# A change to a kernel

A Trainium2 kernel in raw Bass. Each change is traced through the code before it is run; then its result is given, and at the end why.

## The inputs

From the reference program:

~~~python
kernel_name = 'mk_early_fusion_d2_tok_img512_r4_1bf166'
~~~

The reference program's inputs, by name, type and shape:

~~~text
x: float32 [32, 3, 96, 96]
txt: float32 [32, 77, 128]
L0_tok_W_main: float32 [64, 768]
L0_tok_b_main: float32 [64]
L0_tok_W_sx: float32 [16, 768]
L0_tok_b_sx: float32 [16]
L0_tok_W_sy: float32 [16, 768]
L0_tok_b_sy: float32 [16]
L0_tok_ln_g: float32 [128]
L0_tok_ln_b: float32 [128]
L0_attn_qkv1_w: float32 [128, 384]
L0_attn_qkv2_w: float32 [128, 384]
L0_attn_proj_w: float32 [128, 128]
L0_attn_conv1_w: float32 [16, 6]
L0_attn_conv1_b: float32 [16]
L0_attn_conv2_w: float32 [4, 16]
L0_attn_conv2_b: float32 [4]
L0_attn_chain_logit: float32 []
L0_ffn_Wg: float32 [128, 8]
L0_ffn_W1: float32 [8, 128, 256]
L0_ffn_b1: float32 [8, 256]
L0_ffn_W2: float32 [8, 256, 128]
L0_ffn_b2: float32 [8, 128]
L1_attn_Wq: float32 [128, 128]
L1_attn_bq: float32 [128]
L1_attn_Wk: float32 [128, 128]
L1_attn_bk: float32 [128]
L1_attn_Wv: float32 [128, 128]
L1_attn_bv: float32 [128]
L1_attn_Wo: float32 [128, 128]
L1_attn_bo: float32 [128]
L1_attn_rel_k: float32 [137, 16]
L1_attn_rel_v: float32 [137, 16]
L1_ffn_router_w: float32 [128, 8]
L1_ffn_router_b: float32 [8]
L1_ffn_Wi: float32 [8, 128, 512]
L1_ffn_Wh: float32 [8, 128, 512]
L1_ffn_b: float32 [8, 512]
L1_ffn_Wo: float32 [8, 128, 128]
L1_ffn_bo: float32 [8, 128]
~~~

## The kernel

This version passes the check below. Parts that the changes do not touch are left out, as marked.

~~~python
from contextlib import ExitStack, contextmanager
import numpy as np
import concourse.bass as bass
from concourse import mybir
F32 = mybir.dt.float32
F16 = mybir.dt.float16
ALU = mybir.AluOpType
ACT = mybir.ActivationFunctionType
AX_X = mybir.AxisListType.X
B = 32
NT = 36
TX = 77
N = NT + TX
D = 128
H = 8
DK = D // H
LN_EPS = 1e-5
BANK = 512
HB = 4
class Steps:
    def __init__(self, engine, sem, loop=0, per=0):
        self.engine, self.sem, self.base, self.per, self.n = engine, sem, loop * per, per, 0
    def done(self, instruction):
        instruction.then_inc(self.sem, 1)
        self.n += 1
        self.engine.wait_ge(self.sem, self.base + self.n)
    def close(self):
        assert self.n == self.per, (self.n, self.per)
class Phase:
# ... lines 30 to 37 left out
    def sb(self, name, shape, dtype=F32):
        return self.ctx.enter_context(self.nc.sbuf_tensor(f"{self.name}_{name}", shape, dtype))
    def sem(self, name):
        self.sems.append(self.nc.alloc_semaphore(f"{self.name}_{name}"))
        return self.sems[-1]
    def block(self):
        return self.nc.Block()
# ... lines 45 to 65 left out
def tokenize(nc, h, ps, ident, eps, dram):
    CW = 14
    with Phase(nc, "tok") as ph:
# ... lines 69 to 72 left out
        bias = ph.sb("bias", [D, 1])
# ... lines 74 to 78 left out
        loads, txt_in, out_ready, tokT_ready, rows_ready = (ph.sem(s) for s in (
            "loads", "txt_in", "out_ready", "tokT_ready", "rows_ready"))
        var_ready, std_ready, stats_done, dve_step = (ph.sem(s) for s in (
            "var_ready", "std_ready", "stats_done", "dve_step"))
        weights_in = ph.sem("weights_in")
        IB = [11, 11, 10]
        with ph.block() as block:
            @block.sync
            def _(sp):
                sp.dma_start(wv[:], dram["tok_wv"]).then_inc(weights_in, 16)
                sp.dma_start(xv[:], dram["x_v"]).then_inc(loads, 16)
                sp.dma_start(wh[:], dram["tok_wh"]).then_inc(weights_in, 16)
                sp.dma_start(xh[:], dram["x_h"]).then_inc(loads, 16)
                sp.dma_start(bias[:], dram["tok_bias"]).then_inc(weights_in, 16)
                sp.dma_start(gain[:], dram["tok_gain"].partition_broadcast(NT)).then_inc(weights_in, 16)
                sp.dma_start(shift[:], dram["tok_shift"].partition_broadcast(NT)).then_inc(weights_in, 16)
                sp.dma_start(h[NT:N, :, :], dram["txt"].rearrange("b t d -> t b d")).then_inc(txt_in, 16)
                sp.wait_ge(txt_in, 16)
            @block.tensor
            def _(pe):
                pe.wait_ge(weights_in, 80)
                pe.wait_ge(loads, 32)
                b0 = 0
                for k, nb in enumerate(IB):
                    out = ps[:, k, 0:nb * NT]
                    for p in range(4):
                        for c in range(3):
                            pe.matmul(out, wv[:, p, c, :], xv[:, c, 6 * b0:6 * (b0 + nb), p:p + 11:2],
                                      start=(p == 0 and c == 0), stop=False)
                    for p in range(4):
                        for c in range(3):
                            last = pe.matmul(out, wh[:, p, c, :], xh[:, c, b0:b0 + nb, p:p + 11:2, :],
                                             start=False, stop=(p == 3 and c == 2))
                    last.then_inc(out_ready, 1)
                    b0 += nb
                pe.wait_ge(tokT_ready, 3)
                for b in range(B):
                    tr = pe.transpose(ps[0:NT, b // 4, (b % 4) * D:(b % 4 + 1) * D], tokT[:, b * NT:(b + 1) * NT], ident[:])
                    if b % 4 == 3:
                        tr.then_inc(rows_ready, 1)
            @block.scalar
            def _(act):
                b0 = 0
                for k, nb in enumerate(IB):
                    act.wait_ge(out_ready, k + 1)
                    act.activation(tokT[:, b0 * NT:(b0 + nb) * NT], ps[:, k, 0:nb * NT], ACT.Identity,
                                   bias=bias[:]).then_inc(tokT_ready, 1)
                    b0 += nb
                act.wait_ge(var_ready, 1)
                act.activation(t["std"][:], t["var"][:], ACT.Sqrt, bias=eps[0:NT]).then_inc(std_ready, 1)
            @block.vector
            def _(dve):
                steps = Steps(dve, dve_step)
                for k in range(8):
                    dve.wait_ge(rows_ready, k + 1)
                    steps.done(dve.tensor_copy(tok[:, 4 * k:4 * k + 4, :],
                                               ps[0:NT, k, :].rearrange("p (b d) -> p b d", d=D)))
                ln_statistics(dve, steps, tok, NT, t, var_ready, std_ready, stats_done)
                wide = [NT, B, D]
                steps.done(dve.tensor_tensor(tok[:], tok[:], t["mean"][:].unsqueeze(2).broadcast_to(wide), ALU.subtract))
# ... lines 139 to 147 stand in the diff
        with ph.block() as block:
            @block.vector
            def _(dve):
                steps = Steps(dve, dve_step)
                ln_statistics(dve, steps, h, N, t, var_ready, std_ready, stats_done)
                for b in range(B):
                    dve.tensor_scalar(hn[:, b, :], h[:, b, :], t["mean"][:, b:b + 1], t["rstd"][:, b:b + 1],
                                      ALU.subtract, ALU.mult).then_inc(rows_ready, 1)
            @block.tensor
            def _(pe):
                for b in range(B):
                    pe.wait_ge(rows_ready, b + 1)
                    tr = pe.transpose(ps[:, b // 4, (b % 4) * N:(b % 4 + 1) * N], hn[:, b, :], ident[0:N, 0:N])
                    if b % 4 == 3:
                        tr.then_inc(turned, 1)
            @block.scalar
            def _(act):
                act.wait_ge(var_ready, 1)
                act.activation(t["std"][:], t["var"][:], ACT.Sqrt, bias=eps[0:N]).then_inc(std_ready, 1)
                for k in range(B // 4):
                    act.wait_ge(turned, k + 1)
                    act.activation(hT[:, 4 * k:4 * k + 4, :], ps[:, k, 0:4 * N].rearrange("p (b n) -> p b n", n=N),
                                   ACT.Copy).then_inc(moved, 1)
                act.wait_ge(moved, B // 4)
def signal(engine, instruction, sem, count):
    instruction.then_inc(sem, 1)
    engine.wait_ge(sem, count)
def after(engine, sem, count):
    if count > 0:
        engine.wait_ge(sem, count)
def logic_attention(nc, h, hT, ps, ident, dram):
    W = H * N
    R, G, C = 16, 7, 6
    RING, SAVED = 8, 5
    UNITS, STEPS, PAIRS = 15, 8, 4
    HALF = HB * N
    CA, CB, GA, X, Y = 0, 2, 4, 6, 7
    SCORED = (1, 3, 4, 6)
    maps = nc.dram_tensor("la_maps", (SAVED, N, C, W), F32, kind="Internal").ap()
    with Phase(nc, "la") as ph:
        sb = ph.sb
# ... lines 189 to 193 left out
        b1, b2, w_chain = sb("b1", [128, 1]), sb("b2", [128, 1]), sb("w_chain", [N, 1])
        one, tiny = sb("one", [128, 1]), sb("tiny", [128, 1])
        w1, w2 = sb("w1", [128, 4, 16]), sb("w2", [128, 4, 4, 2])
        q, k = sb("q", [128, 2, 2 * N]), sb("k", [128, 2 * N])
        V1, V2 = sb("V1", [N, 5, D]), sb("V2", [N, D])
        P, PT = sb("P", [N, 2, 2, W]), sb("PT", [N, 2, W])
        S, ST = sb("S", [N, 4, 2, W]), sb("ST", [N, 2, W])
        Cr, Cl = sb("Cr", [N, 3, W]), sb("Cl", [N, W])
        pairs, left = sb("pairs", [128, RING, W]), sb("left", [32, 2, W])
        hid, opened = sb("hid", [128, 4, 2, HALF]), sb("opened", [128, 2, 2, HALF])
        gate = sb("gate", [N, 4, W])
# ... lines 205 to 207 left out
        top, total, inv = sb("top", [N, 2, H]), sb("total", [N, 2 * H]), sb("inv", [N, 2 * H])
# ... lines 209 to 214 left out
        s = {n: ph.sem(n) for n in names}
        ring = [ph.sem(f"ring{i}") for i in range(RING)]
        left_in = [ph.sem(f"left_in{i}") for i in range(2)]
        S_saved, ln_saved = ([ph.sem(f"{n}{i}") for i in range(2)] for n in ("S_saved", "ln_saved"))
        gates_in = [ph.sem(f"gates_in{i}") for i in range(2)]
# ... lines 220 to 230 left out
        def banks(bank, parts=N):
# ... lines 232 to 242 left out
        with ph.block() as block:
            @block.sync
            def _(sp):
                for tile, name in loads:
                    sp.dma_start(tile[:], dram[name]).then_inc(s["consts_in"], 16)
                sp.dma_start(w_chain[:], dram["la_chain"].partition_broadcast(N)).then_inc(s["consts_in"], 16)
# ... lines 249 to 309 left out
            def _(pool):
                pool.memset(pairs[:], 0.0).then_inc(s["zeroed"], 1)
                pool.memset(left[:], 0.0).then_inc(s["zeroed"], 1)
                for p in PERIODS:
                    m, c, f, z = p - 1, p, p + 2, p + 3
                    if ok(f):
                        pool.wait_ge(s["inv_ready"], f + 1)
                        for i in range(2):
                            x = by_head(P[:, f % 2, i])
                            pool.tensor_tensor(x, x, per_head(inv[:, i * H:(i + 1) * H]), ALU.mult).then_inc(s["P_ready"], 1)
                    if ok(c):
                        after(pool, s["soft_ready"], c)
                        pool.tensor_tensor(diff[:], S[:, c % 4, 1], S[:, c % 4, 0], ALU.subtract).then_inc(s["diff_ready"], 1)
                    if ok(m):
                        pool.wait_ge(s["mix_step"], 5 * m + 3)
                        pool.tensor_tensor(soft[:], soft[:], Cr[:, m % 3], ALU.add).then_inc(s["two_terms"], 1)
                    if ok(z):
                        for i in range(2):
                            pool.wait_ge(s["top_ready"], 2 * z + i + 1)
                            if i == 0:
                                after(pool, s["prod_made"], 2 * (z - 1))
                            pool.tensor_tensor(by_head(P[:, z % 2, i]), by_head(S[:, z % 4, i]), per_head(top[:, i]),
                                               ALU.subtract).then_inc(s["shifted"], 1)
                    if ok(m):
                        pool.wait_ge(s["E_inv"], m + 1)
                        x = by_head(mix[:, m % 2])
                        pool.tensor_tensor(x, x, per_head(mix_inv[:]), ALU.mult).then_inc(s["E_ready"], 1)
            @block.tensor
            def _(pe):
                def conv(c, g):
# ... lines 340 to 344 left out
                    for i in range(4 if g < G else 1):
# ... lines 346 to 351 left out
                        rows = slice(32 * i, 32 * i + 32)
# ... lines 353 to 550 left out
            def _(dve):
                def sums(f):
# ... lines 553 to 556 left out
                    dve.reciprocal(inv[:], total[:]).then_inc(s["inv_ready"], 1)
# ... lines 558 to 646 left out
                def add_output(e):
                    dve.wait_ge(s["out_made"], e + 1)
                    dve.tensor_tensor(h[:, e, :], ps[0:N, Y, 256:256 + D], h[:, e, :], ALU.add).then_inc(s["added"], 1)
# ... lines 650 to 653 left out
                dve.wait_ge(s["consts_in"], ALL_IN)
# ... lines 655 to 661 left out
                for p in PERIODS:
# ... lines 663 to 677 left out
                        straight_scores(z, 1)
                    if ok(c):
                        absolute(c)
                    if ok(f):
                        turned_softmax(f)
                        values(f)
                    if ok(m):
                        mix_total_of(m)
                    if ok(e):
                        turned_mix(e)
                    if ok(f):
                        transported(f)
                    if ok(e):
                        attended(e)
                    if ok(p + 4):
# ... lines 693 to 727 stand in the diff
                pe.wait_ge(s["gate_ready"], 1)
                for k in range(2):
# ... lines 730 to 781 stand in the diff
                dve.tensor_tensor(gate[:], scores, peak[:].unsqueeze(2).broadcast_to(wide), ALU.subtract).then_inc(s["shifted"], 1)
# ... lines 783 to 789 stand in the diff
                for k in range(2):
                    for r in range(TOP // 8):
                        steps.done(dve.max(best[:, k, r, :], left[:, k, :]))
                        steps.done(dve.match_replace(left[:, k, :], best[:, k, r, :], left[:, k, :], -1.0))
                    steps.done(dve.max(best[:, k, TOP // 8, :], left[:, k, :]))
                    last = best[:, k, TOP // 8, TOP % 8 - 1:TOP % 8]
                    steps.done(dve.tensor_scalar(above[:, k, :], rows[:, k, :], last, None, ALU.is_gt))
                    steps.done(dve.tensor_scalar(equal[:, k, :], rows[:, k, :], last, None, ALU.is_equal))
                    steps.done(dve.tensor_reduce(room[:, k:k + 1], above[:, k, :], AX_X, ALU.add))
                    steps.done(dve.tensor_scalar(room[:, k:k + 1], room[:, k:k + 1], -1.0, float(TOP), ALU.mult, ALU.add))
                    steps.done(dve.tensor_tensor_scan(rank[:, k, :], ones[:], equal[:, k, :], 0.0, ALU.mult, ALU.add))
# ... lines 801 to 822 stand in the diff
    SCALE_COLS = 2
    G4 = -(-N // 4)
    CHUNK = 8
    CHUNKS = -(-N // CHUNK)
    HALVES = ((0, 16), (16, G4))
    Q4 = 4
    with Phase(nc, "ra") as ph:
        sb = ph.sb
        weights = sb("weights", [N, H, B, N])
        q_room = sb("q_room", [128, 2 * B * N])
        k_room = sb("k_room", [128, 4 * G4 * B])
        V = sb("V", [N, B, D])
        w_q, w_k, w_v, w_out = (sb(n, [D, D]) for n in ("w_q", "w_k", "w_v", "w_out"))
        b_q, b_k, b_v, b_out = sb("b_q", [D, 1]), sb("b_k", [D, 1]), sb("b_v", [N, D]), sb("b_out", [N, D])
        rel_k, q_scale, q_bias = sb("rel_k", [D, J]), sb("q_scale", [D, 2]), sb("q_bias", [D, 2])
        half_mask = sb("half_mask", [D, 2])
        top, total, inv = sb("top", [N, 2, H]), sb("total", [N, 2, H]), sb("inv", [N, 2, H])
# ... lines 840 to 851 left out
        s = {n: ph.sem(n) for n in names}
        loads = [(w_q, "ra_w_q"), (w_k, "ra_w_k"), (w_v, "ra_w_v"), (w_out, "ra_w_out"), (b_q, "ra_b_q"), (b_k, "ra_b_k"),
                 (rel_k, "ra_rel_k"), (q_scale, "ra_q_scale"), (half_mask, "ra_half_mask")]
        rows = [(b_v, "ra_b_v"), (b_out, "ra_b_out")]
# ... lines 856 to 862 left out
        with ph.block() as block:
            @block.sync
            def _(sp):
                for tile, name in loads:
                    sp.dma_start(tile[:], dram[name]).then_inc(s["consts_in"], 16)
                for tile, name in rows:
                    sp.dma_start(tile[:], dram[name].partition_broadcast(N)).then_inc(s["consts_in"], 16)
                sp.wait_ge(s["scores_made"], B)
                for part in (slice(0, N - 1), slice(N - 1, N)):
                    sp.dma_start(rel_v[part], dram["ra_rel_v"][part]).then_inc(s["tables_in"], 16)
                sp.dma_start(pick, dram["ra_pick"]).then_inc(s["tables_in"], 16)
            @block.gpsimd
            def _(pool):
                pool.wait_ge(s["consts_in"], ALL_IN)
                pool.tensor_tensor(h[:], h[:], b_out[:].unsqueeze(1).broadcast_to([N, B, D]), ALU.add).then_inc(s["bias_added"], 1)
                for b in range(B):
                    pool.wait_ge(s["inv_ready"], b + 1)
                    zb = by_head(z[:, b % 4])
                    pool.tensor_tensor(zb, zb, inv[:, b % 2].unsqueeze(2).broadcast_to([N, H, N]), ALU.mult).then_inc(s["normed"], 1)
            @block.tensor
            def _(pe):
                def project(c):
# ... lines 885 to 887 left out
                    bank, images = 3 * (c % 2), hT[:, Q4 * c:Q4 * c + Q4, :].rearrange("p b n -> p (b n)")
                    pe.matmul(ps[:, bank, 0:Q4 * N], w_q[:], images, start=True, stop=True).then_inc(s["q_made"], 1)
                    pe.matmul(ps[:, bank + 1, 0:Q4 * N], w_k[:], images, start=True, stop=True)
                    for i in range(Q4):
                        mm = pe.matmul(ps[0:N, bank + 2, i * D:(i + 1) * D], hT[:, Q4 * c + i, :], w_v[:], start=True, stop=True)
                    mm.then_inc(s["kv_made"], 1)
                def far_scores(u):
# ... lines 895 to 897 left out
                    for i, at in enumerate(queries(u)):
                        for j in range(4):
                            rows4 = slice(32 * j, 32 * j + 32)
                            mm = pe.matmul(ps[0:N, 4 * (u % 2) + j, i * 64:(i + 1) * 64], rel_k[rows4, N - 1 - at:J - at],
                                           q[rows4, :, :, at], start=True, stop=True)
                    mm.then_inc(s["far_made"], 1)
                def scores(b):
                    if b >= 1:
                        pe.wait_ge(s["shifted"], b)
# ... lines 907 to 911 left out
                    for t in range(2):
                        for j in range(4):
                            mm = pe.matmul(ps[0:N, j, t * N:(t + 1) * N], weights[:, 2 * j + t, b, :], ident[0:N, 0:N],
                                           start=False, stop=True, skip_group_check=True)
                    mm.then_inc(s["scores_made"], 1)
                def turn(b):
                    pe.wait_ge(s["normed"], b + 1)
                    if b >= 2:
                        pe.wait_ge(s["weights_ready"], b - 1)
                    for hd in range(H):
                        tr = pe.transpose(ps[0:N, 4 + 2 * (b % 2) + hd // HB, hd % HB * N:(hd % HB + 1) * N],
                                          z[:, b % 4, hd * N:(hd + 1) * N], ident[0:N, 0:N])
                    tr.then_inc(s["turned"], 1)
                def far_values(v):
                    if v >= 4:
                        pe.wait_ge(s["y2_dve"] if v % 2 else s["y2_act"], (v - 4) // 2 + 1)
                    for g in range(2 * v, min(2 * v + 2, G4)):
                        for r in range(4):
                            at = 4 * g + r
                            if at < N:
                                mm = pe.matmul(ps[32 * r:32 * r + 32, v % 4, g % 2 * 256:(g % 2 + 1) * 256], rel_v[:, at * DK:at * DK + 32],
                                               weights[:].rearrange("k h b n -> k (h b) n")[:, :, at], start=True, stop=True)
                    mm.then_inc(s["y2_made"], 1)
                def place(c):
                    lo, hi = HALVES[c]
# ... lines 937 to 941 left out
                    for hd in range(H):
                        for r in range(4):
                            n = len(range(4 * lo + r, min(4 * hi, N), 4))
                            mm = pe.matmul(ps[:, 4 + r, 0:n * B], pick[32 * r:32 * r + DK, hd, :],
                                           y2[32 * r:32 * r + DK, 0:n, hd * B:(hd + 1) * B], start=(hd == 0), stop=(hd == H - 1))
                    mm.then_inc(s["pick_made"], 1)
                def near_values(c):
                    if c >= 2:
                        pe.wait_ge(s["yT_ready"], c - 1)
                    bank = 3 * (c % 2)
                    for i in range(Q4):
                        b = Q4 * c + i
                        for t in range(2):
                            for j in range(4):
                                mm = pe.matmul(ps[32 * j:32 * j + 32, bank + t, i * N:(i + 1) * N], V[:, b, 32 * j:32 * j + 32],
                                               weights[:, 2 * j + t, b, :], start=True, stop=True)
                    mm.then_inc(s["near_made"], 1)
                def outputs(c):
                    pe.wait_ge(s["yT_ready"], c + 1)
                    if c >= 2:
                        pe.wait_ge(s["added"], c - 1)
                    for i in range(Q4):
                        mm = pe.matmul(ps[0:N, 3 * (c % 2) + 2, i * D:(i + 1) * D], yT[:, c % 2, i * N:(i + 1) * N], w_out[:],
                                       start=True, stop=True)
                    mm.then_inc(s["out_made"], 1)
                pe.wait_ge(s["consts_in"], ALL_IN)
# ... lines 968 to 1000 left out
            def far_values_out(v):
                n = len(range(2 * v, min(2 * v + 2, G4)))
                lo = 2 * v % 16
                return y2[:, lo:lo + n, :], ps[:, v % 4, 0:n * 256].rearrange("p (g x) -> p g x", g=n)
            def placed(c, r):
                lo, hi = HALVES[c]
# ... lines 1007 to 1009 left out
            def _(act):
# ... lines 1011 to 1021 left out
                for b in range(B + 2):
# ... lines 1023 to 1025 left out
                    if b >= 2:
                        act.wait_ge(s["turned"], b - 1)
                        bank = 4 + 2 * (b % 2)
# ... lines 1029 to 1071 left out
                def add(c):
                    dve.wait_ge(s["out_made"], c + 1)
                    part = h[:, Q4 * c:Q4 * c + Q4, :]
                    dve.tensor_tensor(part, ps[0:N, 3 * (c % 2) + 2, :].rearrange("p (b d) -> p b d", d=D), part,
                                      ALU.add).then_inc(s["added"], 1)
# ... lines 1077 to 1110 left out
def lstm_experts(nc, h, hT, ps, ident, eps, dram, out):
    E, K, T = 8, 2, B
    C = K * N
    P = E // 2
# ... lines 1115 to 1119 left out
    with Phase(nc, "ls") as ph:
        sb = ph.sb
# ... lines 1122 to 1125 left out
            def _(sp):
                sp.dma_start(w_in[:], dram["ls_w_in"]).then_inc(w_in_loaded, 16)
                sp.dma_start(w_rec[:], dram["ls_w_rec"]).then_inc(w_rec_loaded, 16)
# ... lines 1129 to 1135 left out
        bias = sb("bias", [D, E, 4])
# ... lines 1137 to 1154 left out
        wide = [N, T, E]
        with ph.block() as block:
# ... lines 1157 to 1162 left out
                    sp.dma_start(tile[:], dram[name]).then_inc(s["consts_in"], 16)
# ... lines 1164 to 1201 left out
            def _(pe):
# ... lines 1203 to 1213 left out
                for i, m in enumerate((mask, wmask)):
                    pe.wait_ge(s["masks_ready"], i + 1)
                    for k in range(4):
                        tr = pe.transpose(ps[:, i, k * N:(k + 1) * N], m[:, 8 * k:8 * k + 8].rearrange("p t e k -> p (t e k)"),
# ... lines 1218 to 1221 left out
                for t in range(T):
                    for e in range(E):
# ... lines 1224 to 1228 left out
                        for j in range(4):
                            out_j = ps[:, n % 3 * 2 + j // 2, j % 2 * 256:j % 2 * 256 + C]
                            for w, x in PASSES:
                                mm = pe.matmul(out_j, w_in_parts[:, w, e, j, :], xm[:, t % 2, e, :, x, 0:N],
                                               start=((w, x) == PASSES[0]), stop=(t == 0 and (w, x) == PASSES[-1]))
                            if t:
# ... lines 1235 to 1238 left out
                                for w, x in PASSES:
                                    mm = pe.matmul(out_j, w_rec_parts[:, w, e, j, :], state_parts[:, x, e], start=False,
# ... lines 1241 to 1249 left out
            def _(act):
                def turn(i, dst):
                    act.wait_ge(s["turned_made"], i + 1)
                    act.activation(dst, ps[:, i, 0:4 * N].rearrange("p (k n) -> p k n", k=4), ACT.Copy).then_inc(s["turned_ready"], 1)
                def gate(n, j):
# ... lines 1255 to 1263 left out
                def high_part(q):
                    act.wait_ge(s["state_ready"], q + 1)
                    act.activation(state_parts[:, 0, q % P * 2:q % P * 2 + 2].rearrange("p e c -> p (e c)"), state[:],
                                   ACT.Copy).then_inc(s["high_ready"], 1)
                by_part = hT_parts[:].rearrange("p t i n -> p i t n")
                act.activation(by_part[:, 0, :, 0:N], hT[:], ACT.Copy).then_inc(s["hT_high"], 1)
                act.wait_ge(w_in_loaded, 16)
                act.activation(w_in_parts[:, 0], w_in[:], ACT.Copy).then_inc(s["w_in_high"], 1)
                act.wait_ge(w_rec_loaded, 16)
                act.activation(w_rec_parts[:, 0], w_rec[:], ACT.Copy).then_inc(s["w_rec_high"], 1)
# ... lines 1274 to 1278 left out
                act.wait_ge(s["consts_in"], 48)
# ... lines 1280 to 1297 left out
            def _(dve):
                steps = Steps(dve, s["dve_step"])
# ... lines 1300 to 1355 left out
                for k in range(K):
                    chosen = mask[:, :, :, k]
# ... lines 1358 to 1403 left out
def build(nc, dram, out):
    with ExitStack() as ctx:
        def sb(name, shape):
            return ctx.enter_context(nc.sbuf_tensor(name, shape, F32))
        h = sb("h", [N, B, D])
        hT = sb("hT", [D, B, N])
        ident = sb("ident", [128, 128])
        eps = sb("eps", [128, 1])
        ps = ctx.enter_context(nc.psum_tensor("ps", [128, 8, BANK], F32))
        const_in = ctx.enter_context(nc.semaphore("const_in"))
        eps_set = ctx.enter_context(nc.semaphore("eps_set"))
        with nc.Block() as block:
            @block.sync
            def _(sp):
                sp.dma_start(ident[:], dram["ident"]).then_inc(const_in, 16)
                sp.wait_ge(const_in, 16)
            @block.vector
            def _(dve):
                dve.memset(eps[:], LN_EPS).then_inc(eps_set, 1)
                dve.wait_ge(eps_set, 1)
# ... lines 1424 to 1431 stand in the diff
def host_layout(a):
    P = {}
    x = a["x"]
    cells = x.reshape(B, 3, 6, 2, 8, 12, 8)
    v = cells.transpose(3, 4, 6, 1, 0, 2, 5).reshape(128, 3, B * 6, 12)
    P["x_v"] = np.pad(v, ((0, 0), (0, 0), (0, 0), (1, 1)))
    cells = x.reshape(B, 3, 12, 8, 6, 2, 8)
    v = cells.transpose(5, 3, 6, 1, 0, 2, 4).reshape(128, 3, B, 12, 6)
    P["x_h"] = np.pad(v, ((0, 0), (0, 0), (0, 0), (1, 1), (0, 0)))
    wm = a["L0_tok_W_main"].reshape(64, 3, 2, 8, 2, 8)
    wx = a["L0_tok_W_sx"].reshape(16, 3, 2, 8, 2, 8)
    wy = a["L0_tok_W_sy"].reshape(16, 3, 2, 8, 2, 8)
    wv = np.zeros((128, 4, 3, D), np.float32)
    wh = np.zeros((128, 4, 3, D), np.float32)
# ... lines 1446 to 1463 left out
    P["la_w_v"] = np.concatenate([v1, v2], axis=1)
    P["la_w_out"] = a["L0_attn_proj_w"]
    row = np.arange(128)
    which = row % 32 // DK
    P["la_which"] = np.stack([which == i for i in range(2)], 1) * np.float32(DK ** -0.5)
    r4, c8 = row % 32 // 8, row % 8
    P["la_key_hot"] = (r4[:, None] == np.arange(4)).astype(np.float32)
    P["la_w1_rows"] = np.where(c8[:, None] < 6, a["L0_attn_conv1_w"].T[c8 % 6], 0).astype(np.float32)
    P["la_g_hot"] = (row[:, None] // 16 == np.arange(8).reshape(2, 4).T.reshape(-1)).astype(np.float32)
    P["la_w2_rows"] = a["L0_attn_conv2_w"].T[row % 16]
    P["la_b1"] = a["L0_attn_conv1_b"][row % 16].reshape(128, 1)
    P["la_b2"] = a["L0_attn_conv2_b"][row // 2 % 4].reshape(128, 1)
    P["la_chain"] = a["L0_attn_chain_logit"].reshape(1)
    P["ec_w_gate"] = a["L0_ffn_Wg"]
# ... lines 1478 to 1486 stand in the diff
    P["ra_b_v"], P["ra_b_out"] = a["L1_attn_bv"], a["L1_attn_bo"]
    far = a["L1_attn_rel_k"].shape[0] // 2
    place = np.clip(np.arange(2 * N - 1) - (N - 1), -far, far) + far
    P["ra_rel_k"] = np.tile(a["L1_attn_rel_k"][place].T, (H, 1))
    k = np.arange(N)
    P["ra_rel_v"] = np.zeros((N, N + 1, DK), np.float32)
    P["ra_rel_v"][:, :N] = a["L1_attn_rel_v"][np.clip(k[:, None] - k[None, :], -far, far) + far]
    P["ra_rel_v"] = P["ra_rel_v"].reshape(N, (N + 1) * DK)
    odd = np.arange(D) // DK % 2
    P["ra_half_mask"] = np.stack([odd == 0, odd == 1], 1).astype(np.float32)
    P["ra_q_scale"] = P["ra_half_mask"] * np.float32(D ** -0.5)
    pick = np.zeros((4, 32, H, D), np.float32)
    for hd in range(H):
        pick[:, np.arange(DK), hd, hd * DK + np.arange(DK)] = 1.0
# ... lines 1501 to 1503 left out
    gate = [0, 1, 3, 2]
# ... lines 1505 to 1510 left out
def kernel(**inputs):
# ... lines 1512 to 1515 left out
    dram = {k: nc.dram_tensor("in_" + k, v.shape, F32, kind="ExternalInput").ap() for k, v in arrays.items()}
# ... lines 1517 to 1520 left out
~~~

## The check

Each version is built for the chip and then run in the instruction-level simulator with its race detector on. The run must end, and the outputs must be finite and agree with the reference within bounds. A version can fail by a data race, a semaphore race, a deadlock, NaN or inf, wrong values, a read of memory that it has not written, or a refusal by the build. The simulator fills memory that was never written with NaN and refuses most reads of bytes that still belong to an earlier tile.

## Change 1, to the kernel above

~~~diff
--- before.py
+++ after.py
@@ -139,9 +139,10 @@
                 steps.done(dve.tensor_tensor(tok[:], tok[:], t["rstd"][:].unsqueeze(2).broadcast_to(wide), ALU.mult))
                 steps.done(dve.tensor_tensor(tok[:], tok[:], gain[:].unsqueeze(1).broadcast_to(wide), ALU.mult))
                 steps.done(dve.tensor_tensor(h[0:NT, :, :], tok[:], shift[:].unsqueeze(1).broadcast_to(wide), ALU.add))
-def norm_and_turn(nc, name, h, hT, ps, ident, eps):
+def norm_and_turn(nc, name, h, hT, ps, ident, eps, hn=None):
     with Phase(nc, name) as ph:
-        hn = ph.sb("hn", [N, B, D])
+        if hn is None:
+            hn = ph.sb("hn", [N, B, D])
         t = mean_and_rstd(ph, "ln", N)
         var_ready, std_ready, stats_done, dve_step, rows_ready, turned, moved = (ph.sem(s) for s in (
             "var_ready", "std_ready", "stats_done", "dve_step", "rows_ready", "turned", "moved"))
@@ -693,35 +694,92 @@
                         projected(p + 4)
                     if ok(e):
                         add_output(e)
-def expert_choice(nc, h, hT, ps, ident, dram):
-    E, F, TOP = 8, 256, 2 * N // 8
-    HALF = B // 2
-    Q = 4
+def expert_choice(nc, h, hT, ps, ident, eps, dram):
+    E, F, TOP, PLACES = 8, 256, 2 * N // 8, 32
+    HALF, Q = B // 2, 4
+    GROUPS = HALF // Q
     with Phase(nc, "ec") as ph:
         sb = ph.sb
+        hn = sb("hn", [N, B, D])
         w_gate = sb("w_gate", [D, E])
         w1, b1 = sb("w1", [D, E, F]), sb("b1", [128, E, 2])
-        w2 = sb("w2", [128, E, 2, D])
-        b2 = sb("b2", [128, HALF, D])
-        gate = sb("gate", [N, B, E])
+        w2, b2 = sb("w2", [128, E, 2, D]), sb("b2", [128, E, D])
+        place_no = sb("place_no", [N, PLACES])
+        consts_in = ph.sem("consts_in")
+        with ph.block() as block:
+            @block.sync
+            def _(sp):
+                sp.dma_start(w_gate[:], dram["ec_w_gate"]).then_inc(consts_in, 16)
+                sp.dma_start(place_no[:], dram["ec_place_no"].partition_broadcast(N)).then_inc(consts_in, 16)
+                sp.dma_start(b1[:], dram["ec_b1"]).then_inc(consts_in, 16)
+                sp.dma_start(w1[:], dram["ec_w1"]).then_inc(consts_in, 16)
+                sp.dma_start(w2[:], dram["ec_w2"]).then_inc(consts_in, 16)
+                sp.dma_start(b2[:].rearrange("p e d -> p (e d)"), dram["ec_b2"].partition_broadcast(128)).then_inc(consts_in, 16)
+        norm_and_turn(nc, "ec_norm", h, hT, ps, ident, eps, hn)
+        gate, place = sb("gate", [N, B, E]), sb("place", [N, B, E])
         peak, total, inv = sb("peak", [N, B]), sb("total", [N, B]), sb("inv", [N, B])
         rows = sb("rows", [128, 2, N])
         left, best = sb("left", [128, 2, N]), sb("best", [128, 2, 4, 8])
         above, equal, rank = sb("above", [128, 2, N]), sb("equal", [128, 2, N]), sb("rank", [128, 2, N])
         room, ones = sb("room", [128, 2]), sb("ones", [128, N])
-        hid = sb("hid", [128, 2, 2, Q * N])
-        names = ("consts_in scores_made shifted raised gate_ready rows_made rows_ready chosen turned_back "
-                 "bias_made hid_made hid_ready out_made added dve_step").split()
+        hot, weighted = sb("hot", [N, 2, E, Q, PLACES]), sb("weighted", [N, 2, E, Q, PLACES])
+        chosen_x = sb("chosen_x", [D, 2, E, HALF, PLACES])
+        back = sb("back", [128, 2 * GROUPS, E, N])
+        hid = sb("hid", [128, 2, 2, HALF, PLACES])
+        result = sb("result", [128, 2 * GROUPS, E, D])
+        names = ("scores_made shifted raised gate_ready rows_made chosen turned_back place_ready hot_ready weighted_ready "
+                 "gathered chosen_x_ready turned back_ready hid_zero hid_made hid_ready out_made out_ready put_back added dve_step").split()
         s = {n: ph.sem(n) for n in names}
         wide = [N, B, E]
+        def images(q):
+            return slice(Q * q, Q * q + Q)
         with ph.block() as block:
-            @block.sync
-            def _(sp):
-                for tile, name in ((w_gate, "ec_w_gate"), (w1, "ec_w1"), (b1, "ec_b1"), (w2, "ec_w2"), (b2, "ec_b2")):
-                    sp.dma_start(tile[:], dram[name]).then_inc(s["consts_in"], 16)
             @block.tensor
             def _(pe):
-                pe.wait_ge(s["consts_in"], 80)
+                def gather(q):
+                    pe.wait_ge(s["hot_ready"], q + 1)
+                    after(pe, s["chosen_x_ready"], q)
+                    for i in range(Q):
+                        mm = pe.matmul(ps[:, i // 2, i % 2 * 256:(i % 2 + 1) * 256], hn[:, Q * q + i, :], hot[:, q % 2, :, i, :],
+                                       start=True, stop=True)
+                    mm.then_inc(s["gathered"], 1)
+                def turn(q):
+                    pe.wait_ge(s["weighted_ready"], q + 1)
+                    after(pe, s["back_ready"], q)
+                    for e in range(E):
+                        tr = pe.transpose(ps[:, 2 + e // HB, e % HB * N:(e % HB + 1) * N],
+                                          weighted[:, q % 2, e].rearrange("p i s -> p (i s)"), ident[0:N, 0:N])
+                    tr.then_inc(s["turned"], 1)
+                def first(n):
+                    k, e = n // E, n % E
+                    if e == 0:
+                        pe.wait_ge(s["chosen_x_ready"], GROUPS * (k + 1))
+                    for c in range(2):
+                        after(pe, s["hid_ready"], 2 * n - 1 + c)
+                        pe.matmul(ps[:, 4 + c, 0:HALF * TOP], w1[:, e, c * 128:(c + 1) * 128], chosen_x[:, k, e, :, 0:TOP],
+                                  start=True, stop=True).then_inc(s["hid_made"], 1)
+                def second(n):
+                    pe.wait_ge(s["hid_ready"], 2 * n + 2)
+                    after(pe, s["out_ready"], n - 1)
+                    for g in range(GROUPS):
+                        for c in range(2):
+                            mm = pe.matmul(ps[:, 6 + n % 2, g * D:(g + 1) * D], hid[:, n % 2, c, images(g)].rearrange("p i s -> p (i s)"),
+                                           w2[:, n % E, c, :], start=(c == 0), stop=(c == 1))
+                    mm.then_inc(s["out_made"], 1)
+                def put_back(q):
+                    k = q // GROUPS
+                    bank = 4 if q in (5, 7) else 0
+                    pe.wait_ge(s["out_ready"], E * (k + 1))
+                    pe.wait_ge(s["back_ready"], 2 * GROUPS)
+                    pe.wait_ge(s["chosen_x_ready"], 2 * GROUPS)
+                    after(pe, s["added"], q if q < 5 else q - 1)
+                    for e in range(E):
+                        for i in range(Q):
+                            rows_of = slice(32 * i, 32 * i + 32)
+                            mm = pe.matmul(ps[0:N, bank + i, 0:D], back[rows_of, q, e, :], result[rows_of, q, e, :],
+                                           start=(e == 0), stop=(e == E - 1))
+                    mm.then_inc(s["put_back"], 1)
+                pe.wait_ge(consts_in, 96)
                 for b in range(B):
                     mm = pe.matmul(ps[0:N, 0, b * E:(b + 1) * E], hT[:, b, :], w_gate[:], start=True, stop=True)
                 mm.then_inc(s["scores_made"], 1)
@@ -730,52 +788,76 @@
                     tr = pe.transpose(ps[:, 1, k * N:(k + 1) * N], gate[:, k * HALF:(k + 1) * HALF, :].rearrange("p b e -> p (b e)"),
                                       ident[0:N, 0:N])
                 tr.then_inc(s["rows_made"], 1)
-                pe.wait_ge(s["chosen"], 1)
                 for k in range(2):
-                    tr = pe.transpose(ps[0:N, 0, k * 128:(k + 1) * 128], rows[:, k, :], ident[:])
-                tr.then_inc(s["turned_back"], 1)
-                for j in range(8):
-                    lo = j % 4 * Q
-                    if j >= 4:
-                        pe.wait_ge(s["added"], j - 3)
-                    pe.matmul(ps[0:N, 1 + j % 4, :], rows[:, j // 4, :], b2[:, lo:lo + Q, :].rearrange("p b d -> p (b d)"),
-                              start=True, stop=True).then_inc(s["bias_made"], 1)
-                pe.wait_ge(s["added"], 8)
-                with pe.Fori(0, B // Q) as g:
-                    def second(e):
-                        pe.wait_ge(s["hid_ready"], 2 * E * g + 2 * e + 2)
-                        pe.wait_ge(s["added"], 8 + E * g + e - 1)
-                        for i in range(Q):
-                            for c in range(2):
-                                mm = pe.matmul(ps[0:N, 6 + e % 2, i * D:(i + 1) * D], hid[:, e % 2, c, i * N:(i + 1) * N],
-                                               w2[:, e, c, :], start=(c == 0), stop=(c == 1))
-                        mm.then_inc(s["out_made"], 1)
-                    for e in range(E):
-                        for c in range(2):
-                            if e >= 2:
-                                pe.wait_ge(s["hid_ready"], 2 * E * g + 2 * e + c - 3)
-                            pe.matmul(ps[:, 2 + (2 * e + c) % 4, 0:Q * N], w1[:, e, c * 128:(c + 1) * 128],
-                                      hT[:, bass.ds(g * Q, Q), :].rearrange("p b n -> p (b n)"),
-                                      start=True, stop=True).then_inc(s["hid_made"], 1)
-                        if e:
-                            second(e - 1)
-                    second(E - 1)
+                    pe.wait_ge(s["chosen"], k + 1)
+                    pe.transpose(ps[0:N, 7, k * 128:(k + 1) * 128], rank[:, k, :], ident[:]).then_inc(s["turned_back"], 1)
+                pe.wait_ge(s["place_ready"], 2)
+                for q in range(GROUPS):
+                    gather(q)
+                    turn(q)
+                for n in range(2 * E):
+                    first(n)
+                    if n:
+                        second(n - 1)
+                    if n % 2 and n < E:
+                        gather(GROUPS + n // 2)
+                        turn(GROUPS + n // 2)
+                    if n % 2 and n > E:
+                        put_back((n - E) // 2)
+                second(2 * E - 1)
+                for q in range(GROUPS, 2 * GROUPS):
+                    put_back(q)
             @block.scalar
             def _(act):
+                def take_chosen(q):
+                    act.wait_ge(s["gathered"], q + 1)
+                    act.activation(chosen_x[:, q // GROUPS, :, images(q % GROUPS), :].rearrange("p e i s -> p i e s"),
+                                   ps[:, 0:2, :].rearrange("p k (i e s) -> p (k i) e s", e=E, s=PLACES), ACT.Copy)\
+                       .then_inc(s["chosen_x_ready"], 1)
+                def raise_hidden(n):
+                    for c in range(2):
+                        act.wait_ge(s["hid_made"], 2 * n + c + 1)
+                        after(act, s["out_made"], n - 1)
+                        act.activation(hid[:, n % 2, c, :, 0:TOP], ps[:, 4 + c, 0:HALF * TOP].rearrange("p (i s) -> p i s", s=TOP),
+                                       ACT.Gelu, bias=b1[:, n % E, c:c + 1]).then_inc(s["hid_ready"], 1)
                 act.wait_ge(s["shifted"], 1)
                 act.activation(gate[:], gate[:], ACT.Exp).then_inc(s["raised"], 1)
-                with act.Fori(0, B // Q) as g:
-                    for e in range(E):
-                        for c in range(2):
-                            act.wait_ge(s["hid_made"], 2 * E * g + 2 * e + c + 1)
-                            if e >= 2:
-                                act.wait_ge(s["out_made"], E * g + e - 1)
-                            act.activation(hid[:, e % 2, c, :], ps[:, 2 + (2 * e + c) % 4, 0:Q * N], ACT.Gelu,
-                                           bias=b1[:, e, c:c + 1]).then_inc(s["hid_ready"], 1)
+                for q in range(GROUPS):
+                    take_chosen(q)
+                act.wait_ge(s["hid_zero"], 1)
+                for n in range(2 * E):
+                    raise_hidden(n)
+                    if n % 2 and n < E:
+                        take_chosen(GROUPS + n // 2)
             @block.vector
             def _(dve):
                 steps = Steps(dve, s["dve_step"])
+                def one_hot(q):
+                    after(dve, s["gathered"], q - 1)
+                    after(dve, s["weighted_ready"], q - 1)
+                    shape = [N, E, Q, PLACES]
+                    x = hot[:, q % 2]
+                    signal(dve, dve.tensor_tensor(x, place[:, images(q), :].rearrange("p i e -> p e i").unsqueeze(3).broadcast_to(shape),
+                                                  place_no[:].unsqueeze(1).unsqueeze(1).broadcast_to(shape), ALU.is_equal),
+                           s["hot_ready"], q + 1)
+                    after(dve, s["turned"], q - 1)
+                    dve.tensor_tensor(weighted[:, q % 2], x, gate[:, images(q), :].rearrange("p i e -> p e i").unsqueeze(3).broadcast_to(shape),
+                                      ALU.mult).then_inc(s["weighted_ready"], 1)
+                def take_back(q):
+                    dve.wait_ge(s["turned"], q + 1)
+                    dve.tensor_copy(back[:, q].rearrange("p (k e) n -> p k (e n)", k=2), ps[:, 2:4, 0:HB * N]).then_inc(s["back_ready"], 1)
+                def take_result(n):
+                    k, e = n // E, n % E
+                    dve.wait_ge(s["out_made"], n + 1)
+                    dve.tensor_tensor(result[:, GROUPS * k:GROUPS * (k + 1), e, :], ps[:, 6 + n % 2, :].rearrange("p (g d) -> p g d", d=D),
+                                      b2[:, e, :].unsqueeze(1).broadcast_to([128, GROUPS, D]), ALU.add).then_inc(s["out_ready"], 1)
+                def add(q):
+                    bank = 4 if q in (5, 7) else 0
+                    dve.wait_ge(s["put_back"], q + 1)
+                    part = h[:, images(q), :]
+                    dve.tensor_tensor(part, ps[0:N, bank:bank + Q, 0:D], part, ALU.add).then_inc(s["added"], 1)
                 steps.done(dve.memset(ones[:], 1.0))
+                dve.memset(hid[:], 0.0).then_inc(s["hid_zero"], 1)
                 dve.wait_ge(s["scores_made"], 1)
                 scores = ps[0:N, 0, 0:B * E].rearrange("p (b e) -> p b e", e=E)
                 steps.done(dve.tensor_reduce(peak[:], scores, AX_X, ALU.max))
@@ -783,7 +865,7 @@
                 dve.wait_ge(s["raised"], 1)
                 steps.done(dve.tensor_reduce(total[:], gate[:], AX_X, ALU.add))
                 steps.done(dve.reciprocal(inv[:], total[:]))
-                dve.tensor_tensor(gate[:], gate[:], inv[:].unsqueeze(2).broadcast_to(wide), ALU.mult).then_inc(s["gate_ready"], 1)
+                signal(dve, dve.tensor_tensor(gate[:], gate[:], inv[:].unsqueeze(2).broadcast_to(wide), ALU.mult), s["gate_ready"], 1)
                 dve.wait_ge(s["rows_made"], 1)
                 steps.done(dve.tensor_copy(rows[:], ps[:, 1, 0:2 * N].rearrange("p (k n) -> p k n", k=2)))
                 steps.done(dve.tensor_copy(left[:], rows[:]))
@@ -801,22 +883,28 @@
                     steps.done(dve.scalar_tensor_tensor(equal[:, k, :], rank[:, k, :], room[:, k:k + 1], equal[:, k, :],
                                                         ALU.is_le, ALU.mult))
                     steps.done(dve.tensor_tensor(above[:, k, :], above[:, k, :], equal[:, k, :], ALU.add))
-                dve.tensor_tensor(rows[:], rows[:], above[:], ALU.mult).then_inc(s["chosen"], 1)
-                dve.wait_ge(s["turned_back"], 1)
-                steps.done(dve.tensor_copy(gate[:], ps[0:N, 0, 0:B * E].rearrange("p (b e) -> p b e", e=E)))
-                for j in range(8):
-                    dve.wait_ge(s["bias_made"], j + 1)
-                    part = h[:, Q * j:Q * j + Q, :]
-                    signal(dve, dve.tensor_tensor(part, ps[0:N, 1 + j % 4, :].rearrange("p (b d) -> p b d", d=D), part,
-                                                  ALU.add), s["added"], j + 1)
-                with dve.Fori(0, B // Q) as g:
-                    for e in range(E):
-                        dve.wait_ge(s["out_made"], E * g + e + 1)
-                        for i in range(Q):
-                            row = h[:, g * Q + i, :]
-                            one = dve.scalar_tensor_tensor(row, ps[0:N, 6 + e % 2, i * D:(i + 1) * D], gate[:, g * Q + i, e:e + 1],
-                                                           row, ALU.mult, ALU.add)
-                        signal(dve, one, s["added"], 8 + E * g + e + 1)
+                    steps.done(dve.tensor_tensor_scan(rank[:, k, :], ones[:], above[:, k, :], 0.0, ALU.mult, ALU.add))
+                    dve.tensor_tensor(rank[:, k, :], rank[:, k, :], above[:, k, :], ALU.mult).then_inc(s["chosen"], 1)
+                for k in range(2):
+                    dve.wait_ge(s["turned_back"], k + 1)
+                    signal(dve, dve.tensor_copy(place[:, k * HALF:(k + 1) * HALF, :],
+                                                ps[0:N, 7, k * 128:(k + 1) * 128].rearrange("p (b e) -> p b e", e=E)), s["place_ready"], k + 1)
+                one_hot(0)
+                for q in range(GROUPS):
+                    one_hot(q + 1)
+                    take_back(q)
+                for n in range(E):
+                    take_result(n)
+                    if n % 2 == 0:
+                        take_back(GROUPS + n // 2)
+                        if n < E - 2:
+                            one_hot(GROUPS + n // 2 + 1)
+                for n in range(E, 2 * E):
+                    take_result(n)
+                    if n % 2 == 0:
+                        add((n - E) // 2)
+                for q in range(GROUPS, 2 * GROUPS):
+                    add(q)
 def relative_attention(nc, h, hT, ps, ident, dram):
     J = 2 * N - 1
     W = H * N
@@ -1424,8 +1512,7 @@
         tokenize(nc, h, ps, ident, eps, dram)
         norm_and_turn(nc, "la_norm", h, hT, ps, ident, eps)
         logic_attention(nc, h, hT, ps, ident, dram)
-        norm_and_turn(nc, "ec_norm", h, hT, ps, ident, eps)
-        expert_choice(nc, h, hT, ps, ident, dram)
+        expert_choice(nc, h, hT, ps, ident, eps, dram)
         norm_and_turn(nc, "ra_norm", h, hT, ps, ident, eps)
         relative_attention(nc, h, hT, ps, ident, dram)
         lstm_experts(nc, h, hT, ps, ident, eps, dram, out)
@@ -1478,9 +1565,8 @@
     P["ec_w1"] = a["L0_ffn_W1"].transpose(1, 0, 2)
     P["ec_b1"] = a["L0_ffn_b1"].reshape(8, 2, 128).transpose(2, 0, 1)
     P["ec_w2"] = a["L0_ffn_W2"].reshape(8, 2, 128, D).transpose(2, 0, 1, 3)
-    b2 = np.zeros((16, 8, 16, D), np.float32)
-    b2[np.arange(16), :, np.arange(16), :] = a["L0_ffn_b2"]
-    P["ec_b2"] = b2.reshape(128, 16, D)
+    P["ec_b2"] = a["L0_ffn_b2"].reshape(8 * D)
+    P["ec_place_no"] = np.arange(1, 33).astype(np.float32)
     for n, w in (("q", "Wq"), ("k", "Wk"), ("v", "Wv"), ("out", "Wo")):
         P["ra_w_" + n] = a["L1_attn_" + w]
     P["ra_b_q"], P["ra_b_k"] = a["L1_attn_bq"].reshape(D, 1), a["L1_attn_bk"].reshape(D, 1)
~~~

### Trace

1. Hunks in order.
- `norm_and_turn` gains `hn=None`.
- `expert_choice` gets `eps`, a separate loading block on `consts_in`, the nested norm and new tiles.
- PE, ACT and DVE get new programs: gather (banks 0-1), turn (2-3), `first` (4-5), `second` (6-7), `put_back` (0-3 or 4-7).
- `chosen` and `turned_back` now step once per half, and the turned ranks go to bank 7.
- DVE adds a second scan, `place`, `one_hot`, `take_back`, `take_result` and `add`.
- `build` drops its own norm call.
- The host flattens `ec_b2` and adds `ec_place_no`.

2. Does the space fit? The numbers are N=113, E=8, TOP=28, GROUPS=4. Bytes per partition: `hn` 16384, `w1` 8192, `w2` 8192, `b2` 4096, `hot` and `weighted` 8192 each, `chosen_x` 32768, `back` 8·8·113·4=28928, `hid` 8192, `result` 32768, and small tiles about 7900. That is about 163800. With `h` 16384, `hT` 14464 and `ident` 512 it is about 195200. The Trainium skill's SBUF page gives about 208 KiB (212992) usable, so the sum fits with room to spare.

3. Are the constants in before use? Six loads of 16 make 96, and PE has `pe.wait_ge(consts_in, 96)` before `scores_made`. DVE reads `place_no` and `b2` after `scores_made`; ACT reads `b1` after `hid_made`. Both follow PE's wait. `ec_b2` is 1024 values broadcast to [128,1024], matching the rearranged tile. Closed.

4. Do the places come out right? The second scan computes `ones*state + above`, a running count; times `above` it gives 1..28 for chosen tokens and 0 otherwise. `place_no` runs 1..32, so a 0 matches nothing. Slots 28-31 of `hid` stay zero from `memset(hid[:], 0.0)`, and ACT waits for `hid_zero`. Their `result` rows hold a finite bias and meet zero rows of `back`. Values and initialisation hold.

5. The two turned ranks: PE runs
`pe.wait_ge(s["chosen"], k + 1)`, then `pe.transpose(ps[0:N, 7, k * 128:(k + 1) * 128], rank[:, k, :], ident[:])` with `turned_back` +1.
DVE runs `dve.wait_ge(s["turned_back"], k + 1)` and copies `ps[0:N, 7, k * 128:(k + 1) * 128]`.
Could the second transpose overlap the first copy?
- k=0: DVE raises `chosen` to 1 and goes on with its long second selection. PE writes bank 7 columns 0-127 and `turned_back` becomes 1.
- k=1: DVE's last multiply raises `chosen` to 2. PE is then free to write bank 7 columns 128-255.
- DVE's next instruction waits for `turned_back` >= 1, already met long before, and reads bank 7 columns 0-127, partitions 0-112.
Nothing makes PE's second transpose wait for the first copy: its only wait is `chosen` >= 2. Nothing makes the first copy wait for the second transpose: its wait is for 1, not 2. Both are released by the same DVE completion, so overlap is the ordinary schedule.

6. Are disjoint columns enough? The Trainium skill's PSUM page says a TensorE write and a VectorE read in one bank and 32-partition quadrant at once raise a collision, disjoint columns included, and asks for guarding by bank. Both accesses span all four quadrants of bank 7. The replaced code raised `turned_back` once, after both transposes, so it had no such overlap. This is a PSUM bank conflict.

7. Gather and turn. `one_hot(q)` waits `gathered` and `weighted_ready` for q-1, so gather q-2 has left the `hot` slot. It also waits `turned` q-1 before writing `weighted`. `gather(q)` waits `chosen_x_ready` q, so ACT has left banks 0-1; `turn(q)` waits `back_ready` q, so DVE has left banks 2-3. For q=0, bank 0 follows DVE's score read through `place_ready`. Closed.

8. Hidden banks. `first(n)` waits `hid_ready` 2n-1+c, exactly the activation of (n-1, c), so bank 4+c is free. For n=1 this is 1 and 2; for n=15 it is 29 and 30. `raise_hidden(n)` waits `out_made` n-1, so `second(n-2)` has left the `hid` slot. `second(n)` waits `out_ready` n-1, freeing bank 6+n%2; bank 7's first user, `second(1)`, comes after `place_ready` 2. Closed. The moving width is 16·28=448, within a bank.

9. Is there a cycle?
- PE at n=1 does `second(0)`, `gather(4)`, `turn(4)`. DVE prepared `one_hot(4)` in its earlier loop, then does `take_result(0)`, `take_back(4)`, `one_hot(5)`.
- PE at n=7 does `gather(7)` with `hot_ready` 8 from DVE's n=4 trip. `first(8)` needs `chosen_x_ready` 8, given by ACT after `raise_hidden(7)`.
- PE at n=9 does `put_back(0)` with `out_ready` 8 and `back_ready` 8, both met by DVE's n=7. DVE waits for it in `add(0)` after `take_result(8)`, whose `second(8)` PE issues just before.
- At the end `put_back(4)` needs `out_ready` 16 and `added` 4; `take_result(15)` and `add(3)` precede.
No cycle.

10. The return. Row tiles i=0..3 of `put_back` go to different banks `bank + i`, which meets the row-tile warning. q=4 waits `added` 4; q=5 uses banks 4-7 with `added` 4 and `out_ready` 16; q=6 waits 5; q=7 waits 6, which is `add(5)`. Each bank set is free before reuse.

11. Weighing: space, values, initialisation and order in the main pipeline all hold. The one opening is bank 7 in step 5, where PE's write and DVE's read are released together with no order between them. The columns are disjoint, so a detector that looks only at bytes would let it by; one that follows banks should report it. The forecast is a data race in the form of a PSUM bank conflict, before any output is compared.

Verdict before the run: it fails with a data race (chance of passing: 33 in 100).

### Result

The version failed with a data race.

~~~text
PsumBankConflict: PSUM bank conflict (core 0): PE WRITE(ps) and the earlier DVE READ(ps) both use PSUM bank 7, partitions 0-31, and nothing orders them: the earlier instruction is DVE instruction #1237 and engine PE is only synchronized with DVE instructions through #1236.
Prior Instruction I-16794 : DVE TensorCopy wait:S[ec_turned_back]>=1 out=[dt.float32@ec_place_set:[[256, 113], [1, 128]]] in=[dt.float32@ps_set+3584:[[4096, 113], [1, 128]]]  update:S[ec_place_ready]++1
Current Instruction I-15960 :  PE Matmult wait:S[ec_chosen]>=2 out=[dt.float32@ps_set+3712:[[4096, 113], [1, 128]]] in=[dt.float32@ident_set:[[128, 128], [1, 128]], dt.float32@ec_rank_set+113:[[226, 128], [1, 113]]] start_tensor_calc=True stop_tensor_calc=True is_transpose=True tile_size=(128, 128) tile_position=(0, 0)  update:S[ec_turned_back]++1
~~~

## Trying a fix

Steps 5 and 6 found this fault: DVE #1237 is the copy released at `ec_turned_back` 1, and PE knows DVE only through #1236, the multiply giving `ec_chosen` 2. DVE's first copy must wait for both transposes; this keeps the early first one.

~~~diff
--- before.py
+++ after.py
@@ -887,5 +887,5 @@
                     dve.tensor_tensor(rank[:, k, :], rank[:, k, :], above[:, k, :], ALU.mult).then_inc(s["chosen"], 1)
                 for k in range(2):
-                    dve.wait_ge(s["turned_back"], k + 1)
+                    dve.wait_ge(s["turned_back"], 2)
                     signal(dve, dve.tensor_copy(place[:, k * HALF:(k + 1) * HALF, :],
                                                 ps[0:N, 7, k * 128:(k + 1) * 128].rearrange("p (b e) -> p b e", e=E)), s["place_ready"], k + 1)
~~~

Both writes to bank 7 now end before DVE's first read of it. No cycle arises: DVE raises `chosen` to 2 before the wait, and PE needs nothing else for the two transposes. `second(1)` still reuses bank 7 only after `place_ready` 2. The remaining risk is a fault hidden later in the gather or return pipeline; its bank waits, recounted, look closed. Chance of passing: 88 in 100.

The patched version passed the check.

The pass confirms that the added order closes the bank 7 conflict; the chip was not tried. The patch cures the fault and gives up the copy of half 0 before the second transpose ends. "DVE's first copy must wait for both transposes" is too strong: PE's second transpose could instead wait for `place_ready` 1, which DVE raises without needing that transpose as long as its own wait stays `k + 1`.

## Why change 1 failed

The deciding rule is on the Trainium skill's PSUM page: two engines that use one bank and one 32-partition quadrant have to be ordered, whatever the columns. Before the change the single `turned_back` count, raised after the last transpose, gave that order. A chip would be harmed when the two accesses overlap: the page reports a collision error and wrong data for colliding readers.

The trace in hindsight. Step 5 decided it, and step 6 supplied the bank rule. The result settles the doubt left in step 11, whether the detector looks at banks or only at bytes: it reports the bank although the columns are disjoint.

To carry over. When one completion count is split into one per half so that a reader on another engine can start early, check that the writer's next half goes to another PSUM bank or to other 32-partition quadrants of that bank, or is ordered against the reader; disjoint columns of one bank do not suffice.
